# A change to a kernel

A Trainium2 kernel in Tile. Each change is traced through the code before it is run; then its result is given, and at the end why.

## The inputs

From the reference program:

~~~python
kernel_name = 'mk_adaln_d2_jaxref_r4_f5d11f'
~~~

The reference program's inputs, by name, type and shape:

~~~text
L0_attn_x: float32 [8, 512, 256]
L0_attn_norm_w: float32 [256]
L0_attn_Wq: float32 [256, 256]
L0_attn_Wk: float32 [256, 256]
L0_attn_Wv: float32 [256, 256]
L0_attn_Wqf: float32 [16, 16]
L0_attn_Wkf: float32 [16, 16]
L0_attn_Wout: float32 [512, 256]
L0_ffn_W_r: float32 [256, 256]
L0_ffn_W_k: float32 [256, 256]
L0_ffn_W_v: float32 [256, 256]
L0_ffn_mu_r: float32 [256]
L0_ffn_mu_k: float32 [256]
L0_c: float32 [8, 256]
L0_wmod: float32 [256, 1536]
L1_attn_w_qkv: float32 [256, 768]
L1_attn_w_proj: float32 [256, 256]
L1_attn_b_proj: float32 [256]
L1_ffn_w1_w: float32 [1024, 256]
L1_ffn_w1_s: float32 [1024]
L1_ffn_w2_w: float32 [1024, 256]
L1_ffn_w2_s: float32 [1024]
L1_ffn_h1_w: float32 [1024, 1024]
L1_ffn_h1_s: float32 [1024]
L1_ffn_h2_w: float32 [1024, 1024]
L1_ffn_h2_s: float32 [1024]
L1_ffn_w3_w: float32 [256, 1024]
L1_ffn_w3_s: float32 [256]
L1_c: float32 [8, 256]
L1_wmod: float32 [256, 1536]
~~~

## The kernel

This version passes the check below. Parts that the changes do not touch are left out, as marked.

~~~python
from contextlib import ExitStack
import concourse.bass as bass
import concourse.tile as tile
from concourse import mybir
from concourse.masks import make_identity
from concourse._compat import with_exitstack
FP = mybir.dt.float32
BF = mybir.dt.bfloat16
FR = mybir.dt.float32r
I32 = mybir.dt.int32
AF = mybir.ActivationFunctionType
ALU = mybir.AluOpType
AX = mybir.AxisListType
PSUM = bass.MemoryType.PSUM
P = 128
B, T, D = 8, 512, 256
H, HD = 16, 16
NTB = T // P
NC = D // P
# ... lines 20 to 23 left out
BIG = 3.0e38
PAD = (24, 32)
def bcast(ap, shape, axis):
    return ap.unsqueeze(axis).to_broadcast(list(shape))
@with_exitstack
def adaln_two_layers_kernel(ctx: ExitStack, tc: tile.TileContext, t, out):
    nc = tc.nc
    const = ctx.enter_context(tc.tile_pool(name="const", bufs=1))
    def load(pool, name, shape, src, eng=None):
# ... lines 33 to 46 stand in the diff
    nc.vector.memset(eps5, 1e-5)
    eps6 = const.tile([P, 1], FP, name="eps6", tag="eps6")
    nc.vector.memset(eps6, 1e-6)
    one = const.tile([P, 1], FP, name="one", tag="one")
    nc.vector.memset(one, 1.0)
    half = const.tile([P, 2], FP, name="half", tag="half")
    nc.vector.memset(half, 0.0)
# ... lines 54 to 109 stand in the diff
        mv = pool.tile([P, NTB, 2], FP, name="mv", tag="mv", bufs=2)
        sd = pool.tile([P, NTB], FP, name="sd", tag="sd", bufs=2)
        rstd = pool.tile([P, NTB], FP, name="rstd", tag="rstd", bufs=2)
        xn = pool.tile([P, NTB, D], FP, name="xn", tag="xn", bufs=bufs)
        for j in range(NTB):
            nc.vector.bn_stats(st[:, j, :], x[:, j, :])
            nc.vector.bn_aggr(mv[:, j, :], st[:, j, :])
        nc.scalar.activation(sd, mv[:, :, 1], AF.Sqrt, bias=eps5)
        nc.vector.reciprocal(rstd, sd)
        for j in range(NTB):
            nc.vector.tensor_scalar(
                xn[:, j, :], x[:, j, :], mv[:, j, 0:1], rstd[:, j : j + 1], ALU.subtract, ALU.mult
            )
        return xn
    def transposed(psum, src, put):
        for c in range(NC):
            ps = psum.tile([P, T], FP, name="mm", tag="mm")
            for j in range(NTB):
                nc.tensor.transpose(ps[:, j * P : (j + 1) * P], src[:, j, c * P : (c + 1) * P], ident)
            put(c, ps)
    def project(psum, w, col, src):
        ps = psum.tile([P, T], FP, name="mm", tag="mm")
        n = w.shape[1]
        for k in range(n):
            nc.tensor.matmul(
                ps, w[:, k, col : col + P], src[:, k, :T], start=(k == 0), stop=(k == n - 1)
            )
        return ps
    def project_rows(psum, src, w, put, col=0):
        n = w.shape[1]
        for j in range(0, NTB, 2):
            ps = psum.tile([P, 2, D], FP, name="mm", tag="mm")
            for i in range(2):
                for k in range(n):
                    nc.tensor.matmul(
                        ps[:, i, :],
                        src[:, k, (j + i) * P : (j + i + 1) * P],
                        w[:, k, col : col + D],
# ... lines 148 to 151 left out
    def mod_rows(pool, b, first, n, bufs=2):
        bc = pool.tile([P, n, D], FP, name="bc", tag="bc", bufs=bufs)
        nc.sync.dma_start(out=bc, in_=mod_dram[b, first : first + n, :].partition_broadcast(P))
        return bc
    def split(parts, src, rest=None):
        nc.vector.tensor_copy(parts[0], src)
        (rest or nc.vector).tensor_tensor(parts[1], src, parts[0].bitcast(FP), ALU.subtract)
    with ExitStack() as lctx:
        wp = lctx.enter_context(tc.tile_pool(name="w0", bufs=1))
        tok = lctx.enter_context(tc.tile_pool(name="tok0", bufs=1))
        fm = lctx.enter_context(tc.tile_pool(name="fm0", bufs=1))
        atp = lctx.enter_context(tc.tile_pool(name="at0", bufs=2))
        sc = lctx.enter_context(tc.tile_pool(name="sc0", bufs=3, space=PSUM))
        mm = lctx.enter_context(tc.tile_pool(name="mm0", bufs=2, space=PSUM))
        only0 = ExitStack()
# ... lines 167 to 172 stand in the diff
            nc.sync.dma_start(out=w, in_=t[name].rearrange("(k p) n -> p k n", p=P))
# ... lines 174 to 194 stand in the diff
            first, later = wmask[h0 : h0 + 64, 0, :], wmask[h0 : h0 + 64, 1, :]
            nc.gpsimd.affine_select(
                out=first, in_=first, pattern=[[-1, P]], compare_op=ALU.is_ge, fill=-1e30, base=0, channel_multiplier=1
            )
            nc.gpsimd.affine_select(
                out=later, in_=later, pattern=[[-1, P]], compare_op=ALU.is_ge, fill=-1e30, base=WIN, channel_multiplier=1
            )
            nc.gpsimd.affine_select(
                out=later, in_=later, pattern=[[1, P]], compare_op=ALU.is_ge, fill=-1e30, base=0, channel_multiplier=-1
            )
        hot = wp.tile([P, 2], FP, name="hot", tag="hot")
        for e in range(2):
            nc.vector.tensor_reduce(hot[:, e : e + 1], ident[:, 16 * (1 - e) :: 32], AX.X, ALU.add)
        hot2 = wp.tile([P, 2], FP, name="hot2", tag="hot2")
        nc.vector.tensor_scalar(hot2, hot, 2.0, None, ALU.mult)
        maxima = wp.tile([P, 8, P + 16], FP, name="maxima", tag="maxima")
# ... lines 211 to 217 stand in the diff
        def when(time, what):
            plan.append((min(time, END0) + STEP0 * max(time - END0, 0.0), len(plan), what))
# ... lines 220 to 226 stand in the diff
            nc.scalar.activation(held["r"], held["r"], AF.Exp, scale=-0.5)
        def better(held, var, add):
            r, v = held["r"], tok.tile([P, NTB], FP, name="rt", tag="rt", bufs=2)
            nc.vector.scalar_tensor_tensor(v, var, add, r, ALU.add, ALU.mult)
            nc.vector.tensor_tensor(v, v, r, ALU.mult)
            nc.vector.tensor_scalar(v, v, -0.5, 1.5, ALU.mult, ALU.add)
            nc.vector.tensor_tensor(r, r, v, ALU.mult)
        def normed(when, x, first, at_root, last, name, by_act=True):
            held = {}
            def stats(j):
                if j == 0:
                    held["st"] = tok.tile([P, NTB, 6], FP, name="st", tag="st", bufs=2)
                    held["mv"] = tok.tile([P, NTB, 2], FP, name="mv", tag="mv", bufs=2)
                nc.vector.bn_stats(held["st"][:, j, :], x()[:, j, :])
                nc.vector.bn_aggr(held["mv"][:, j, :], held["st"][:, j, :])
            def spread():
                better(held, held["mv"][:, :, 1], 1e-5)
                off = held["off"] = tok.tile([P, NTB], FP, name="off", tag="off", bufs=2)
                nc.vector.scalar_tensor_tensor(off, held["mv"][:, :, 0], -1.0, held["r"], ALU.mult, ALU.mult)
            def norm(j):
                if j == 0:
                    held["x"] = tok.tile([P, NTB, D], FP, name=name, tag=name)
                dst, src = held["x"][:, j, :], x()[:, j, :]
                r, off = held["r"][:, j : j + 1], held["off"][:, j : j + 1]
                if by_act:
                    nc.scalar.activation(dst, src, AF.Identity, bias=off, scale=r)
                else:
                    nc.vector.tensor_scalar(dst, src, r, off, ALU.mult, ALU.add)
            for j in range(NTB):
                when(first[j], lambda j=j: stats(j))
                when(last[j], lambda j=j: norm(j))
            when(at_root, lambda: root(held, held["mv"][:, :, 1], eps5))
            when(at_root + 0.25, spread)
            return held
        def prepare(b):
# ... lines 262 to 271 stand in the diff
                [t0 - 21.3 + 0.3 * j for j in range(NTB)],
# ... lines 273 to 283 stand in the diff
                else:
                    nc.gpsimd.tensor_tensor(x, x, h, ALU.add)
            for i, at in enumerate((-16.5, -15.8, -11.9, -11.2)):
                when(t0 + at, lambda i=i: modulated(i))
            rms = {}
            def squares(j):
                if j == 0:
                    rms["ss"] = tok.tile([P, NTB], FP, name="ss", tag="ss", bufs=2)
                junk = tok.tile([P, T], BF, name="junk", tag="junk", bufs=2)[:, :D]
                nc.vector.tensor_tensor_reduce(
                    junk, ln["x"][:, j, :], ln["x"][:, j, :], 1.0 / D, 0.0, ALU.mult, ALU.add, rms["ss"][:, j : j + 1]
# ... lines 295 to 300 stand in the diff
            when(t0 - 13.7, lambda: root(rms, rms["ss"], eps6))
            when(t0 - 13.4, lambda: better(rms, rms["ss"], 1e-6))
            when(t0 - 12.6, scaled)
            def by_features(c):
                ps = held["hT", c] = mm.tile([P, T], FP, name="mm", tag="mm")
                for j in range(NTB):
                    nc.tensor.transpose(ps[:, j * P : (j + 1) * P], held["hr"][:, j, c * P : (c + 1) * P], ident)
            def kept_features(c):
                if c == 0:
                    hTs[b] = fm.tile([P, NC, T], FP, name="hT", tag="hT")
                nc.scalar.copy(hTs[b][:, c, :], held.pop(("hT", c)))
# ... lines 312 to 314 left out
            def projected(c, which):
                if which == "m":
                    ps = mm.tile([P, T], FP, name="mm", tag="mm")
                    nc.tensor.matmul(ps, wqk, held["q", c], start=True, stop=True)
                else:
                    ps = project(mm, wq if which == "q" else wk, c * P, hTs[b])
                held[which, c, "ps"] = ps
            def whole(c):
                held["q", c] = tok.tile([P, T], FP, name="qf", tag="flat", bufs=2)
                nc.vector.tensor_copy(held["q", c], held["q", c, "ps"])
            def apart(c, which, e):
                if e == 0:
                    ready[b, c, which] = fm.tile(
# ... lines 328 to 333 stand in the diff
                    AF.Identity,
                    bias=0.0 if bias is None else bias[:, e : e + 1],
                    scale=half[:, e : e + 1],
                )
            for c, which, at, *then in (
                (0, "q", -7.5, -4.5, -4.1), (0, "k", -6.5, -6.0, -5.75), (0, "m", -3.3, -3.05, -2.8),
                (1, "q", 4.85, 5.95, 7.4), (1, "k", 5.85, 6.2, 6.45), (1, "m", 7.5, 7.8, 8.1),
            ):
                when(t0 + at, lambda c=c, which=which: projected(c, which))
                if which == "q":
                    when(t0 + at + 0.5, lambda c=c: whole(c))
                for e in range(2):
                    when(t0 + then[e], lambda c=c, which=which, e=e: apart(c, which, e))
            def values_of(j):
                ps = held["v", j] = mm.tile([P, 2, D], FP, name="mm", tag="mm")
                for i in range(2):
                    for k in range(NC):
                        nc.tensor.matmul(
                            ps[:, i, :],
                            hTs[b][:, k, (j + i) * P : (j + i + 1) * P],
                            wv[:, k, :],
                            start=(k == 0),
                            stop=(k == NC - 1),
                        )
            def kept_values(j, e):
                vo, vs = vones[b % 2], vswap[b % 2]
                if e is None:
                    nc.scalar.copy(
                        vo[:, j : j + 2, :, 0:HD], held["v", j].rearrange("p j (h d) -> p j h d", d=HD)
                    )
                else:
# ... lines 365 to 371 stand in the diff
        def lin_scores(m, e, bank, p, ps):
            k, qm = ready[m // 2, m % 2, "k"], ready[m // 2, m % 2, "m"]
            o, mats = 0, []
            for kb in ((0,), (1,), (2, 3))[bank]:
                n = T - kb * P
                for i in range(2):
                    r = slice(64 * p + 32 * i, 64 * p + 32 * i + 32)
                    mats.append(
# ... lines 380 to 385 left out
            def post():
                at = ats[m, e, bank, p] = atp.tile(
# ... lines 388 to 390 left out
                for o0 in ((0,), (0,), (0, 256))[bank]:
                    d = at[:, :, o0 : o0 + P]
                    nc.gpsimd.affine_select(
                        out=d, in_=d, pattern=[[0, 2], [1, P]], compare_op=ALU.is_ge, fill=0.0,
# ... lines 395 to 397 left out
        def win_scores(m, h, p, ps):
            q, k = ready[m // 2, m % 2, "q"], ready[m // 2, m % 2, "k"]
            mats, posts = [], []
            for ii in range(4):
                for i in range(2):
                    for e in range(2):
# ... lines 404 to 406 left out
                        mats.append(
# ... lines 408 to 413 left out
                for i in range(2):
                    def post(i=i, ii=ii, blk=4 * h + ii):
                        junk = tok.tile([P, T], BF, name="junk", tag="junk", bufs=2)[:, :P]
                        col = 64 * p + 32 * i + 16
                        nc.vector.tensor_tensor_reduce(
                            junk, ps[:, i, ii * P : (ii + 1) * P], wmask[:, int(blk > 0), :], -1.0, BIG,
                            ALU.add, ALU.min, maxima[:, blk, col : col + 1],
                        )
                    posts.append(post)
            return mats, posts
        def shifted(m, e):
            b, c = m // 2, m % 2
            ps = sums["A", e] = mm.tile([P, T], FP, name="mm", tag="mm")
            here = slice(64 * e, 64 * e + 64)
            for i in range(8):
                nc.tensor.transpose(
                    ps[:, 64 * i : 64 * i + 64], maxima[here, i, 16 * e : 16 * e + P], ident[here, here]
                )
        def kept_shifted(m, e):
            qs = ready[m, "qs", e] = fm.tile([P, T], FP, name="qs", tag="qs", bufs=2)
            nc.vector.tensor_tensor(qs, sums["A", e], ready[m // 2, m % 2, "q"][:, e, :], ALU.add)
        def win_weights(m, h, p, ps):
            k = ready[m // 2, m % 2, "k"]
            mats = []
            for jj in range(4):
                j = 4 * h + jj
                n = min(P, T - 64 * j)
                for i in range(2):
                    for e in range(2):
                        r = slice(64 * p + 32 * i, 64 * p + 32 * i + 32)
                        mats.append(
                            lambda i=i, e=e, jj=jj, j=j, n=n, r=r: nc.tensor.matmul(
                                ps[64 * e : 64 * e + 64, i, jj * P : jj * P + n],
                                k[r, e, 64 * j : 64 * j + 64], ready[m, "qs", e][r, 64 * j : 64 * j + n],
# ... lines 448 to 450 left out
            def post():
                at = aws[m, h, p] = rp.tile([P, 2, T], FP, name="aw", tag="aw", bufs=4)
                n = T if h == 0 else T - 64
                nc.scalar.activation(at[:, :, :n], ps[:, :, :n], AF.Exp, scale=0.25)
                for e in range(2):
                    d = at[64 * e : 64 * e + 64].rearrange("p i (j q) -> p (i j) q", q=P)
                    cuts = [(d[:, :, :64], 1)]
                    if h == 0:
                        cuts.append((d[:, :, 64:], -1))
                    else:
                        cuts += [(d[:, 4 * i : 4 * i + 3, 64:], -1) for i in range(2)]
                    for d, sign in cuts:
                        nc.gpsimd.affine_select(
                            out=d, in_=d, pattern=[[0, d.shape[1]], [sign, 64]], compare_op=ALU.is_ge, fill=0.0,
# ... lines 465 to 468 left out
        def step(s):
            m, i = divmod(s, 10)
            todo = []
            if i in (0, 2, 4, 5, 7, 9):
                if m < 2 * B:
                    e, bank = divmod((0, 2, 4, 5, 7, 9).index(i), 3)
                    for p in range(2):
                        todo.append(lin_scores(m, e, bank, p, sc.tile([P, 2, T], FP, name="sc", tag="sc")))
            else:
                h, p = divmod((1, 3, 6, 8).index(i), 2)
                if m > 0:
                    todo.append(win_weights(m - 1, h, 1 - p, sc.tile([P, 2, T], FP, name="sc", tag="sc")))
                if m < 2 * B:
                    todo.append(win_scores(m, h, p, sc.tile([P, 2, T], FP, name="sc", tag="sc")))
            n = max([len(x) for x, _ in todo], default=0)
            w = 4 if n == 16 else 2
            for a in range(0, n, w):
                for mats, _ in todo:
                    for f in mats[a : a + w]:
                        f()
            posts = [f for _, posts in todo for f in posts]
# ... lines 490 to 493 left out
        def lin_values(m, e):
            b, c = divmod(m, 2)
            sums[m, e] = mm.tile([P, T], FP, name="mm", tag="mm")
            for kb in range(NTB):
                bank, o = ((0, 0), (1, 0), (2, 0), (2, 256))[kb]
                for g in range(NG):
                    nc.tensor.matmul(
                        sums[m, e][32 * g : 32 * g + 32, kb * P : T],
                        vones[b % 2][:, kb, c * 8 + 2 * g + e, :],
                        ats[m, e, bank, g // 2][:, g % 2, o : o + T - kb * P],
# ... lines 504 to 506 left out
        def win_values(m):
            b, c = divmod(m, 2)
            for e in range(2):
                sums[m, 2 + e] = mm.tile([P, T], FP, name="mm", tag="mm")
            for j in range(8):
                w = min(P, T - 64 * j)
                for e in range(2):
                    here = slice(64 * e, 64 * e + 64)
                    for g in range(NG):
                        v = (
                            vones[b % 2][here, j // 2, c * 8 + 2 * g + e, :]
                            if j % 2 == e
                            else vswap[b % 2][here, j // 2, c * 4 + g, :]
                        )
                        nc.tensor.matmul(
                            sums[m, 2 + e][32 * g : 32 * g + 32, 64 * j : 64 * j + w],
                            v,
                            aws[m, j // 4, g // 2][here, g % 2, (j % 4) * P : (j % 4) * P + w],
# ... lines 525 to 528 left out
        def kept_sums(m, i):
            ys = tok.tile([P, T], FP, name="ys", tag="ys", bufs=3)
            nc.scalar.copy(ys, sums[m, i])
            sums[m, i] = ys
        def by_tokens(m, i):
            ps = mm.tile([P, NTB, NG, 32], FP, name="mm", tag="mm")
            for j in range(NTB):
                nc.tensor.transpose(ps[:, j].rearrange("p g d -> p (g d)"), sums[m, i][:, j * P : (j + 1) * P], ident)
            sums[m, i] = ps
        def normalized(m, i):
            b, c = divmod(m, 2)
            e, n = i % 2, 2 * (i // 2) + c
            if e == 0:
                rows[b, n] = tok.tile([P, NTB, P], FP, name="rows", tag="rows", bufs=2)
            ps = sums.pop((m, i))
            rz = tok.tile([P, NTB, NG], FP, name="rz", tag="rz", bufs=2)
            if i < 2:
                nc.vector.tensor_scalar(rz, ps[:, :, :, HD], 1e-6, None, ALU.add)
# ... lines 547 to 549 left out
            nc.vector.tensor_tensor(
                rows[b, n].rearrange("p j (g e d) -> p j g e d", e=2, d=HD)[:, :, :, e, :],
                ps[:, :, :, 0:HD],
                bcast(rz, [P, NTB, NG, HD], 3),
                ALU.mult,
            )
        def finish(b):
            t0 = 20 * b
            held = {}
            def scaled_weights(i):
                bc = rp.tile([P, 1, D], FP, name="br", tag="br")
                nc.sync.dma_start(out=bc, in_=mod_dram[b, 2 + i : 3 + i, :].partition_broadcast(P))
                w, n = ((wout, 4), (wfv, 2))[i]
                held["w", i] = rp.tile([P, n, D], FP, name=f"ws{i}", tag=("xr", "ws1")[i])
                nc.gpsimd.tensor_tensor(held["w", i], w, bcast(bc[:, 0, :], [P, n, D], 1), ALU.mult)
            when(t0 + 26.0, lambda: scaled_weights(0))
            when(t0 + 41.2, lambda: scaled_weights(1))
            def features(c):
                ps = held["c", c] = mm.tile([P, T], FP, name="mm", tag="mm")
                for j in range(NTB):
                    nc.tensor.transpose(ps[:, j * P : (j + 1) * P], rows[b, c][:, j, :], ident)
            def kept_features(c):
                held["cat", c] = (rp if c else fm).tile([P, T], FP, name=f"cat{c}", tag=f"cat{c}", bufs=1 if c else 2)
                nc.scalar.copy(held["cat", c], held.pop(("c", c)))
            for c, at in enumerate((13.95, 23.95, 24.4, 34.4)):
                when(t0 + at, lambda c=c: features(c))
                when(t0 + at + 0.15, lambda c=c: kept_features(c))
            def token_product(key, w, n, src, j, i):
                if i == 0:
                    held[key] = mm.tile([P, 2, D], FP, name="mm", tag="mm")
                for k in range(n):
                    nc.tensor.matmul(
                        held[key][:, i, :],
                        src(k)[:, (j + i) * P : (j + i + 1) * P],
# ... lines 584 to 587 left out
            def added(j):
                x = xs0[b]
                nc.vector.tensor_tensor(x[:, j : j + 2, :], x[:, j : j + 2, :], held.pop("o"), ALU.add)
# ... lines 591 to 594 left out
            ln = normed(
                when,
                lambda: xs0[b],
                [t0 + i for i in (35.6, 35.8, 36.28, 36.29)],
                t0 + (36.5 if b < B - 1 else 37.0),
                [t0 + (37.4 if b < B - 1 else 37.6) + 0.15 * j for j in range(NTB)],
                "hr",
                b == B - 1,
            )
            def by_features(c):
                ps = held["hT", c] = mm.tile([P, T], FP, name="mm", tag="mm")
                for j in range(NTB):
                    nc.tensor.transpose(ps[:, j * P : (j + 1) * P], ln["x"][:, j, c * P : (c + 1) * P], ident)
            def modulated(c):
                if c == 0:
                    held["h"] = rp.tile([P, NC, T + 1], FP, name="hf", tag="hf")
                    nc.vector.memset(held["h"][:, :, 0:1], 0.0)
                nc.scalar.activation(
# ... lines 613 to 615 left out
                    bias=modf[:, 0, c, b : b + 1],
                    scale=modf[:, 1, c, b : b + 1],
# ... lines 618 to 621 left out
            def mixed(i, c):
                h = held["h"]
                if i == 0:
                    held["df"] = rp.tile([P, NC, T], FP, name="df", tag="df")
                    nc.gpsimd.tensor_tensor(held["df"], h[:, :, 1:], h[:, :, :T], ALU.subtract)
                    return
                name, mu = (None, ("xk", muk), ("xr", mur))[i]
                if c == 0:
                    held[name] = rp.tile([P, NC, T], FP, name=name, tag=name)
                nc.vector.scalar_tensor_tensor(
                    held[name][:, c, :], held["df"][:, c, :], mu[:, c : c + 1], h[:, c, :T], ALU.mult, ALU.add
# ... lines 633 to 636 left out
            def keys(c):
                held["k", c] = project(mm, wfk, c * P, held["xk"])
            def squared(c):
                if c == 0:
                    held["ka"] = rp.tile([P, NC, T], FP, name="ka", tag="df")
                ps = held.pop(("k", c))
                if b < B - 1:
                    relu = tok.tile([P, T], FP, name="relu", tag="rot")
                else:
                    relu = rp.tile([P, 2, T], FP, name="relu", tag="aw", bufs=4)[:, 0, :]
                nc.scalar.activation(relu, ps, AF.Relu)
                nc.vector.tensor_tensor(held["ka"][:, c, :], ps, relu, ALU.mult)
# ... lines 649 to 651 left out
            def gate(j):
                if j == 0:
                    held["rg"] = rp.tile([P, NTB, D], FP, name="rg", tag="xk")
                nc.scalar.activation(held["rg"][:, j : j + 2, :], held.pop("r"), AF.Exp, scale=-1.0)
            def gate_of(i):
                if i == 0:
                    nc.scalar.activation(held["rg"], held["rg"], AF.Ln, bias=one)
# ... lines 659 to 662 left out
            for j, at in ((0, 44.5), (2, 45.4)):
                for i in range(2):
                    when(t0 + at + 0.2 * i, lambda j=j, i=i: token_product("r", wr, NC, lambda k: held["xr"][:, k, :], j, i))
                when(t0 + at + 0.45, lambda j=j: gate(j))
            def out_of(j, i):
                x = xs0[b]
                if i == 0:
                    r = held["rg"][:, j : j + 2, :]
                    nc.vector.tensor_tensor(r, r, held.pop("o"), ALU.mult)
                else:
                    nc.gpsimd.tensor_tensor(
                        x[:, j : j + 2, :], x[:, j : j + 2, :], held["rg"][:, j : j + 2, :], ALU.add
# ... lines 675 to 682 left out
        for s in range(20 * B + 9):
# ... lines 684 to 686 left out
        for m in range(2 * B):
            t0 = 10 * m
            when(t0 + 9.45, lambda m=m: shifted(m, 0))
            when(t0 + 9.5, lambda m=m: shifted(m, 1))
            for e in range(2):
                when(t0 + 6.45 + 5 * e, lambda m=m, e=e: lin_values(m, e))
                when(t0 + 6.8 + 5 * e, lambda m=m, e=e: kept_sums(m, e))
                when(t0 + 7.4 + 5 * e, lambda m=m, e=e: by_tokens(m, e))
                when(t0 + 7.7 + 5 * e, lambda m=m, e=e: normalized(m, e))
                when(t0 + 9.75 + 0.1 * e, lambda m=m, e=e: kept_shifted(m, e))
                when(t0 + 20.95 + 0.1 * e, lambda m=m, e=e: kept_sums(m, 2 + e))
# ... lines 698 to 703 stand in the diff
        got1 = {}
        def bring(i):
            if i == 0:
                got1["wqkv"] = wp.tile([P, NC, 3 * D], FP, name="wqkv", tag="wqkv")
                nc.sync.dma_start(out=got1["wqkv"], in_=t["L1_attn_w_qkv"].rearrange("(k p) n -> p k n", p=P))
            elif i == 1:
                got1["rope"] = fm.tile([P, 2, T], FP, name="rope", tag="qm", bufs=2)
                nc.sync.dma_start(out=got1["rope"][:, 0, :], in_=t["rope_cos"])
                nc.sync.dma_start(out=got1["rope"][:, 1, :], in_=t["rope_sin"])
            elif i == 2:
# ... lines 714 to 716 left out
                nc.gpsimd.affine_select(
                    out=diag, in_=diag, pattern=[[-1, P]], compare_op=ALU.is_ge, fill=-4e9, base=0, channel_multiplier=1
                )
            elif i == 3:
                home = [rp.tile([P, 2, T], FP, name="home", tag="aw", bufs=4) for _ in range(2)]
                got1["wproj"], wps[0] = (home[0][:, i, :].rearrange("p (k n) -> p k n", k=NC) for i in range(2))
                got1["bproj"], got1["bc"] = (home[1][:, 0, i * D : (i + 1) * D] for i in range(2))
                nc.sync.dma_start(out=got1["wproj"], in_=w_proj)
                nc.sync.dma_start(out=got1["bproj"], in_=t["L1_attn_b_proj"].partition_broadcast(P))
                nc.sync.dma_start(out=got1["bc"], in_=mod_dram[0, 4, :].partition_broadcast(P))
            else:
                only0.close()
                fpool = got1["ffn"] = ctx.enter_context(tc.tile_pool(name="ffn_w", bufs=1, side="right"))
                lp = got1["lp"] = only1.enter_context(tc.tile_pool(name="only1", bufs=1, side="right"))
                got1["wproj"] = load(lp, "wproj", [P, NC, D], w_proj)
                got1["bproj"] = load(lp, "bproj", [P, D], t["L1_attn_b_proj"].partition_broadcast(P))
# ... lines 733 to 736 left out
                for name in ("w1_s_cols", "w2_s_cols", "h1_s_cols", "h2_s_cols"):
                    full[name] = load(fpool, name, [P, NF], t[name])
                full["w3_s"] = load(fpool, "w3_s", [P, D], t["L1_ffn_w3_s"].partition_broadcast(P))
# ... lines 740 to 743 left out
        only1, full = ExitStack(), {}
        for i, at in enumerate((146.2, 150.0, 157.0, 171.5)):
            when(at, lambda i=i: bring(i))
        when1(48.2, lambda: bring(4))
        for i, name in enumerate(("w1T", "w2T")):
# ... lines 749 to 757 left out
        def look(m):
            raw = looks[m] = got1["lp"].tile([P, 1024], FP, name="raw", tag="raw")
            nc.sync.dma_start(out=raw.rearrange("p (k n) -> p k n", k=raws[m].shape[1]), in_=raws[m])
# ... lines 761 to 767 left out
        def looked():
            worst = got1["lp"].tile([P, 1], FP, name="worst", tag="worst")
            nc.vector.tensor_reduce(worst, full["low"], AX.X, ALU.max)
            ps = mm.tile([P, T], FP, name="mm", tag="mm")
# ... lines 772 to 775 left out
        def prepare1(b):
            t0 = 24 * b
            def fetch():
                xs1[b] = tok.tile([P, NTB, D], FP, name="x", tag="x", bufs=4)
# ... lines 780 to 786 left out
            in_time(begin, fetch)
            ln = normed(
# ... lines 789 to 796 left out
            def fold(i):
                if i == 0:
                    held["bc"] = mod_rows(got1["lp"], b, 4, 1, 2)[:, 0, :] if b else got1["bc"]
                    if b:
                        wps[b] = got1["ffn"].tile([P, NC, D], FP, name="wps", tag="wps", bufs=2)
                elif i == 1:
                    bc = held["bc"]
                    nc.gpsimd.tensor_tensor(wps[b], got1["wproj"], bcast(bc, [P, NC, D], 1), ALU.mult)
                    nc.gpsimd.tensor_tensor(bc, bc, got1["bproj"], ALU.mult)
                else:
                    h = xs1[b][:, 2 * i - 4 : 2 * i - 2, :]
                    nc.gpsimd.tensor_tensor(h, h, bcast(held["bc"], [P, 2, D], 1), ALU.add)
# ... lines 809 to 813 left out
            def by_features(c):
                ps = mm.tile([P, T], FP, name="mm", tag="mm")
                for j in range(NTB):
                    nc.tensor.transpose(ps[:, j * P : (j + 1) * P], ln["x"][:, j, c * P : (c + 1) * P], ident)
                held["hT", c] = ps
            def modulated(c):
                if c == 0:
                    home = (fm, "qm", 2) if b == 1 else ((fm, "hT", 1), (tok, "hr", 1))[b % 2]
                    hT1[b] = home[0].tile([P, NC, T], FP, name="hT", tag=home[1], bufs=home[2])
                nc.scalar.activation(
# ... lines 824 to 826 left out
                    bias=modf[:, 2, c, b : b + 1],
                    scale=modf[:, 3, c, b : b + 1],
                )
            for c, at in enumerate(((148.38, 149.4), (168.65, 168.95), (t0 - 24.55, t0 - 18.55))[min(b, 2)]):
                in_time(at, lambda c=c: by_features(c))
                in_time(at + (0.12, 0.45, 0.2, 0.45)[min(b, 3)], lambda c=c: modulated(c))
            def rotation(c, which, in_time, at, then, turn, last):
                got = {}
                def projected(k):
                    if k == 0:
                        got["ps"] = mm.tile([P, T], FP, name="mm", tag="mm")
                    col = (D if which == "k" else 0) + c * P
                    nc.tensor.matmul(
                        got["ps"], got1["wqkv"][:, k, col : col + P], hT1[b][:, k, :], start=(k == 0), stop=(k == NC - 1)
                    )
                def copied():
                    got["flat"] = tok.tile([P, T], FP, name="flat", tag="flat", bufs=2)
                    nc.scalar.copy(got["flat"], got["ps"])
                def swapped():
                    got["rot"] = tok.tile([P, T], FP, name="rot", tag="rot")
                    nc.vector.stream_shuffle(got["rot"], got["flat"], swap)
                def rotated(i):
                    flat, rot = got["flat"], got["rot"]
                    dst, m1, op = ((rot, got1["rope"][:, 1, :], ALU.mult), (flat, got1["rope"][:, 0, :], ALU.mult), (flat, rot, ALU.add))[i]
                    nc.gpsimd.tensor_tensor(dst, dst, m1, op)
                def apart(e):
                    if e == 0:
                        ready1[b, c, which] = fm.tile(
                            [P, 2, T], FP, name=which, tag="q" + which, bufs=3 if which == "k" else 2
                        )
                    nc.scalar.activation(
                        ready1[b, c, which][:, e, :],
                        got["flat"],
                        AF.Identity,
                        bias=hot[:, e : e + 1] if which == "k" else 0.0,
                        scale=half[:, e : e + 1],
# ... lines 863 to 871 left out
            for c, which, at, begin, then, turn, last in (
# ... lines 873 to 876 left out
            ):
                if b == 0:
                    rotation(c, which, when, (begin, begin), then, turn, last)
                else:
# ... lines 881 to 883 left out
                    rotation(c, which, when1, (at, at + (0.05 if near else 1)), at + (0.5 if near else 1.6), turn, (at + 5.3, at + 6.1))
            def values_of(j, i):
                if i == 0:
                    held["v"] = mm.tile([P, 2, D], FP, name="mm", tag="mm")
# ... lines 888 to 895 left out
            def kept_values(j):
                ps = held.pop("v")
                nc.scalar.copy(vones[b % 2][:, j : j + 2, :, 0:HD], ps.rearrange("p j (h d) -> p j h d", d=HD))
# ... lines 899 to 904 left out
        def scores(n, step):
# ... lines 906 to 908 left out
            ps = sc.tile([P, 2, T], FP, name="sc", tag="sc")
            o, mats, posts = 0, [], []
            for qb in ((3,), (2,), (1, 0))[bank]:
                m = (qb + 1) * P
                for i, g in enumerate(gs):
# ... lines 914 to 922 left out
                    def post(i=i, g=g, qb=qb, m=m, o=o):
                        col = 32 * g + 16
                        junk = tok.tile([P, T], BF, name="junk", tag="junk", bufs=2)
                        nc.vector.tensor_tensor_reduce(
# ... lines 927 to 931 left out
                            ALU.add,
                            ALU.min,
                            maxima[:, NTB * e + qb, col : col + 1],
# ... lines 935 to 942 left out
            ps = mm.tile([P, T], FP, name="mm", tag="mm")
# ... lines 944 to 952 left out
        def weights(n, step):
# ... lines 954 to 957 left out
            ps = sc.tile([P, 2, T], FP, name="sc", tag="sc")
# ... lines 959 to 988 left out
            yss[n] = mm.tile([P, T], FP, name="mm", tag="mm")
# ... lines 990 to 1004 left out
            ps = mm.tile([P, NTB, NG, 32], FP, name="mm", tag="mm")
# ... lines 1006 to 1011 left out
                rows1[b, c] = tok.tile([P, NTB, P], FP, name="rows", tag="rows", bufs=2)
# ... lines 1013 to 1097 left out
        t0 = 24 * B
# ... lines 1099 to 1111 left out
        def modulated8(c):
            if c == 0:
                held8["h"] = fm.tile([P, NC, T], FP, name="hT", tag="hT")
            nc.scalar.activation(
# ... lines 1116 to 1118 left out
                bias=modf[:, 4, c, 0:1],
# ... lines 1120 to 1128 left out
            ps = held8[f] = sc.tile([P, 2, T], FP, name="sc", tag="sc")
# ... lines 1130 to 1151 left out
        for f, at in enumerate((200.0, 200.6, 203.7, 209.6, 211.0, 214.0, 215.0, 216.0)):
# ... lines 1153 to 1159 left out
    def feed_forward(exact):
        with ExitStack() as fctx:
# ... lines 1162 to 1166 left out
            tok = fctx.enter_context(tc.tile_pool(name=f"tok2{exact}", bufs=2 if exact else 1))
            if exact:
                tok.tile([P, PAD[1]], FP, name="pad1", tag="pad1", bufs=1)
            hp = fctx.enter_context(tc.tile_pool(name=f"hw{exact}", bufs=1 if exact else 3))
            mm = fctx.enter_context(tc.tile_pool(name=f"mm2{exact}", bufs=8, space=PSUM))
            if exact:
                h1 = hp.tile([P, NF, DH], FR, name="h1", tag="h1")
                for dst, name in ((h1, "h1T"), (h2, "h2T")):
                    src = t[name].rearrange("(k p) n -> p k n", p=P)
# ... lines 1176 to 1195 left out
            def times(name, n, col, parts):
                ps = mm.tile([P, T], FP, name="mm", tag="mm")
                if exact:
                    w, col = full[name], col
                else:
# ... lines 1201 to 1204 left out
                    col = 0
# ... lines 1206 to 1228 left out
            for b in range(B):
# ... lines 1230 to 1232 left out
                bc = mod_rows(tok, b, 5, 1, 2 if exact else 1)
# ... lines 1234 to 1258 left out
                    ps = mm.tile([P, 2, D], FP, name="mm", tag="mm")
# ... lines 1260 to 1340 left out
~~~

## The check

Each version is built for the chip and then run in the instruction-level simulator with its race detector on. The run must end, and the outputs must be finite and agree with the reference within bounds. A version can fail by a data race, a semaphore race, a deadlock, NaN or inf, wrong values, a read of memory that it has not written, or a refusal by the build. The simulator fills memory that was never written with NaN and refuses most reads of bytes that still belong to an earlier tile. Tile gives a tile its slot at its first write; tiles of one tag take their slots in the order in which the code first writes them, while other ready work may be reordered; a deadlock over slots is found when the kernel is built. The race detector takes semaphore waits and drains, with what follows from them, as order. Queue order serves between TensorE's matmuls and transposes, except in the row-tile case below; on another engine it does not order a compute instruction's write after an earlier compute instruction's read, whatever the distance. It also counts as data races, when nothing orders them, two engines on one PSUM bank and 32-partition quadrant, reads included; two matmuls from different row tiles of one tiling mode into one bank and quadrant; and two Pool instructions in which different Q7 cores both read or both write the same 16 partitions, the cores being counted from each operand's start partition. A wait on an engine's compute instruction covers its earlier compute instructions. Most reads of SBUF or PSUM bytes last written under another tensor's name are refused, padding included.

## Change 1, to the kernel above

~~~diff
--- before.py
+++ after.py
@@ -33,14 +33,6 @@
         dst = pool.tile(list(shape), FP, name=name, tag=name)
         (eng or nc.sync).dma_start(out=dst, in_=src)
         return dst
-    ini = ExitStack()
-    ipool = ini.enter_context(tc.tile_pool(name="ini", bufs=1, side="right"))
-    c_sb, wm_sb = [], []
-    for layer in range(2):
-        c_sb.append(load(ipool, f"c{layer}", [P, NC, B], t[f"L{layer}_cT"].rearrange("(k p) b -> p k b", p=P)))
-        wm_sb.append(
-            load(ipool, f"wm{layer}", [P, NC, 6 * D], t[f"L{layer}_wmod"].rearrange("(k p) n -> p k n", p=P))
-        )
     ident = const.tile([P, P], FP, name="ident", tag="ident")
     make_identity(nc, ident)
     eps5 = const.tile([P, 1], FP, name="eps5", tag="eps5")
@@ -54,56 +46,9 @@
     for g in range(NG):
         nc.vector.memset(half[32 * g : 32 * g + 16, 0:1], 1.0)
     nc.vector.tensor_scalar(half[:, 1:2], half[:, 0:1], -1.0, 1.0, ALU.mult, ALU.add)
-    mod = ipool.tile([B, 6, D], FP, name="mod", tag="mod")
     dram = ctx.enter_context(tc.tile_pool(name="dram", bufs=1, space=bass.MemoryType.DRAM))
     mod_dram = dram.tile([B, 6, D], FP, name="mod_dram", tag="mod_dram")
     modf = const.tile([P, 6, NC, B], FP, name="modf", tag="modf")
-    with tc.tile_pool(name="ps_ini", bufs=4, space=PSUM) as psi:
-        def clamp(dst, src):
-            neg = ipool.tile([B, D], FP, name="neg", tag="neg", bufs=2)
-            sgn = ipool.tile([B, D], FP, name="sgn", tag="sgn", bufs=2)
-            val = ipool.tile([B, D], FP, name="val", tag="val", bufs=2)
-            nc.vector.tensor_copy(val, src)
-            nc.vector.tensor_scalar(neg, val, -1.0, 0.25, ALU.mult, ALU.max)
-            nc.vector.tensor_tensor(neg, neg, val, ALU.max)
-            nc.vector.tensor_scalar(sgn, val, 0.0, 2.0, ALU.is_ge, ALU.mult)
-            nc.vector.scalar_tensor_tensor(dst, sgn, -1.0, neg, ALU.add, ALU.mult)
-        sT = []
-        for layer in range(2):
-            s = ipool.tile([P, NC, B], FP, name=f"s{layer}", tag=f"s{layer}")
-            nc.scalar.activation(s, c_sb[layer], AF.Silu)
-            sT.append(s)
-        def rows(layer, v):
-            ps = psi.tile([P, 512], FP, name="psi", tag="psi")
-            for k in range(NC):
-                nc.tensor.matmul(
-                    ps[:B, :D],
-                    sT[layer][:, k, :],
-                    wm_sb[layer][:, k, v * D : (v + 1) * D],
-                    start=(k == 0),
-                    stop=(k == NC - 1),
-                )
-            return ps[:B, :D]
-        nc.vector.tensor_scalar_add(mod[:, 0, :], rows(0, 1), 1.0)
-        nc.vector.tensor_copy(mod[:, 1, :], rows(0, 0))
-        for i, (layer, v) in enumerate(((0, 2), (0, 5), (1, 2), (1, 5))):
-            clamp(mod[:, 2 + i, :], rows(layer, v))
-        psf = psi.tile([P, 512], FP, name="psf", tag="psf", bufs=1)
-        psf = psf[:, : 6 * NC * B].rearrange("p (v c b) -> p v c b", v=6, c=NC)
-        for i, (layer, v) in enumerate(((0, 3), (0, 4), (1, 0), (1, 1), (1, 3), (1, 4))):
-            for c in range(NC):
-                for k in range(NC):
-                    nc.tensor.matmul(
-                        psf[:, i, c, :],
-                        wm_sb[layer][:, k, v * D + c * P : v * D + (c + 1) * P],
-                        sT[layer][:, k, :],
-                        start=(k == 0),
-                        stop=(k == NC - 1),
-                    )
-        for i in range(6):
-            nc.vector.tensor_scalar_add(modf[:, i], psf[:, i], float(i % 2))
-        nc.sync.dma_start(out=mod_dram, in_=mod)
-    ini.close()
     x_mid = dram.tile([B, T, D], FP, name="x_mid", tag="x_mid")
     def layernorm(pool, x, bufs=2):
         st = pool.tile([P, NTB, 6], FP, name="st", tag="st", bufs=2)
@@ -167,6 +112,20 @@
         rp = only0.enter_context(tc.tile_pool(name="only0", bufs=1, side="right"))
         def weight(name, n=NC, cols=D):
             return load(rp, name, [P, n, cols], t[name].rearrange("(k p) n -> p k n", p=P))
+        xs0, sT, wm = {}, [], []
+        cs = [load(const, f"c{i}", [P, NC, B], t[f"L{i}_cT"].rearrange("(k p) b -> p k b", p=P)) for i in range(2)]
+        xs0[0] = tok.tile([P, NTB, D], FP, name="x", tag="x", bufs=4)
+        nc.sync.dma_start(out=xs0[0], in_=t["L0_attn_x"][0].rearrange("(j p) d -> p j d", p=P))
+        for layer in range(2):
+            home = (lambda: atp.tile([P, 2, T], FP, name="wm", tag="at0", bufs=4)) if layer == 0 else (
+                lambda: rp.tile([P, 2, T], FP, name="wm", tag="aw", bufs=4)
+            )
+            wm.append([home() for _ in range(3)])
+        def load_wm(layer):
+            for i, w in enumerate(wm[layer]):
+                src = t[f"L{layer}_wmod"].rearrange("(k p) n -> p k n", p=P)
+                nc.sync.dma_start(out=w, in_=src[:, :, i * T : (i + 1) * T])
+        load_wm(0)
         wqkv0 = wp.tile([P, NC, 3 * D], FP, name="wqkv", tag="wqkv")
         wq, wk, wv = (wqkv0[:, :, i * D : (i + 1) * D] for i in range(3))
         for w, name in ((wq, "L0_attn_Wq"), (wk, "L0_attn_Wk"), (wv, "L0_attn_Wv")):
@@ -174,21 +133,87 @@
         wqf = load(rp, "wqf", [P, P], t["Wqf_blocks"])
         wkf = load(rp, "wkf", [P, P], t["Wkf_blocks"])
         normw = load(rp, "normw", [P, NC], t["norm_w_cols"])
+        load_wm(1)
         wout = weight("L0_attn_Wout", 4)
         wr, wfk, wfv = weight("W_rT"), weight("W_kT"), weight("W_vT")
         mur = load(rp, "mur", [P, NC], t["mu_r_cols"])
         muk = load(rp, "muk", [P, NC], t["mu_k_cols"])
-        for w in (wq, wk, wv):
-            for k in range(NC):
-                nc.gpsimd.tensor_scalar(w[:, k, :], w[:, k, :], normw[:, k : k + 1], None, ALU.mult)
         wqk = wp.tile([P, P], FP, name="wqk", tag="wqk")
         wT = [rp.tile([P, P], FP, name=f"wT{i}", tag=f"wT{i}") for i in range(2)]
-        ps = mm.tile([P, T], FP, name="mm", tag="mm")
-        for i, w in enumerate((wqf, wkf)):
-            nc.tensor.transpose(ps[:, i * P : (i + 1) * P], w, ident)
-            nc.vector.tensor_copy(wT[i], ps[:, i * P : (i + 1) * P])
-        nc.tensor.matmul(ps[:, 2 * P : 3 * P], wT[0], wT[1], start=True, stop=True)
-        nc.vector.tensor_copy(wqk, ps[:, 2 * P : 3 * P])
+        def folded(i):
+            if i == 0:
+                ps = got0["wqk"] = mm.tile([P, T], FP, name="mm", tag="mm")
+                for j, w in enumerate((wqf, wkf)):
+                    nc.tensor.transpose(ps[:, j * P : (j + 1) * P], w, ident)
+                return
+            ps = got0["wqk"]
+            if i == 1:
+                for j in range(2):
+                    nc.vector.tensor_copy(wT[j], ps[:, j * P : (j + 1) * P])
+                nc.tensor.matmul(ps[:, 2 * P : 3 * P], wT[0], wT[1], start=True, stop=True)
+            else:
+                nc.vector.tensor_copy(wqk, ps[:, 2 * P : 3 * P])
+        got0 = {}
+        for layer in range(2):
+            silu = const.tile([P, NC, B], FP, name=f"s{layer}", tag=f"s{layer}")
+            nc.scalar.activation(silu, cs[layer], AF.Silu)
+            sT.append(silu)
+        s_all = rp.tile([P, NC, T], FP, name="sall", tag="xr")[:, :, :P]
+        nc.scalar.activation(s_all, bcast(cs[0][:, :, 0], [P, NC, P], 2), AF.Silu)
+        mod_a = rp.tile([P, 2, T], FP, name="mod", tag="aw", bufs=4)[:B].rearrange("p i (j d) -> p (i j) d", d=D)
+        mod_b = rp.tile([P, NC, T], FP, name="mod", tag="df")[:B, 0, :]
+        clamps = rp.tile([P, NC, T], FP, name="clamps", tag="xk")
+        def clamp(dst, src):
+            p, n = src.shape
+            neg, sgn = clamps[:p, 0, :n], clamps[:p, 1, :n]
+            nc.vector.tensor_scalar(neg, src, -1.0, 0.25, ALU.mult, ALU.max)
+            nc.vector.tensor_tensor(neg, neg, src, ALU.max)
+            nc.vector.tensor_scalar(sgn, src, 0.0, 2.0, ALU.is_ge, ALU.mult)
+            nc.vector.scalar_tensor_tensor(dst, sgn, -1.0, neg, ALU.add, ALU.mult)
+        def mod_product(ps, weights, layer, col, n):
+            w, o = wm[layer][col // T], col % T
+            for k in range(NC):
+                nc.tensor.matmul(ps, weights[:, k, :], w[:, k, o : o + n], start=(k == 0), stop=(k == NC - 1))
+        def on_every_row():
+            ps = got0["bc"] = sc.tile([P, 2, T], FP, name="sc", tag="sc")
+            for o, v in ((D, 1), (0, 0)):
+                mod_product(ps[:, 0, o : o + D], s_all, 0, v * D, D)
+            mod_product(ps[:, 1, :D], s_all, 0, 2 * D, D)
+        def by_batches(layer):
+            if layer == 0:
+                ps = got0["rows"] = sc.tile([P, 2, T], FP, name="sc", tag="sc")
+                mod_product(ps[:B, 0, :], sT[0], 0, 0, T)
+                ps = ps[:B, 1, :]
+            else:
+                ps = got0["rows"] = mm.tile([P, T], FP, name="mm", tag="mm")
+                ps = ps[:B]
+            for i, v in enumerate((2, 5)):
+                mod_product(ps[:, i * D : (i + 1) * D], sT[layer], layer, v * D, D)
+        def kept_batches(layer, i=1):
+            ps = got0["rows"]
+            if i == 0:
+                nc.vector.tensor_scalar_add(mod_a[:, 0, :], ps[:B, 0, D:], 1.0)
+                nc.vector.tensor_copy(mod_a[:, 1, :], ps[:B, 0, :D])
+            elif layer == 0:
+                clamp(mod_a[:, 2:4, :].rearrange("p v d -> p (v d)"), ps[:B, 1, :])
+                nc.sync.dma_start(out=mod_dram[:, 0:4, :], in_=mod_a)
+            else:
+                clamp(mod_b, ps[:B])
+                nc.sync.dma_start(out=mod_dram[:, 4:6, :], in_=mod_b.rearrange("p (v d) -> p v d", d=D))
+        def mod_features(i):
+            if i == 0:
+                got0["f"] = sc.tile([P, 2, T], FP, name="sc", tag="sc")
+            psf = got0["f"][:, 0, : 6 * NC * B].rearrange("p (v c b) -> p v c b", v=6, c=NC)
+            layer, v = ((0, 3), (0, 4), (1, 0), (1, 1), (1, 3), (1, 4))[i]
+            for c in range(NC):
+                w, o = wm[layer][v // 2], v % 2 * D + c * P
+                for k in range(NC):
+                    nc.tensor.matmul(
+                        psf[:, i, c, :], w[:, k, o : o + P], sT[layer][:, k, :], start=(k == 0), stop=(k == NC - 1)
+                    )
+            if i == 5:
+                for i in range(6):
+                    nc.vector.tensor_scalar_add(modf[:, i], psf[:, i], float(i % 2))
         wmask = rp.tile([P, 2, P], FP, name="wmask", tag="wmask")
         nc.gpsimd.memset(wmask, 0.0)
         for h0 in (0, 64):
@@ -211,7 +236,11 @@
         nc.gpsimd.memset(maxima, 0.0)
         vones = [wp.tile([P, NTB, H, 32], FP, name=f"vo{i}", tag=f"vo{i}") for i in range(2)]
         vswap = [rp.tile([P, NTB, H // 2, 32], FP, name=f"vs{i}", tag=f"vs{i}") for i in range(2)]
-        for v in vones + vswap:
+        nc.gpsimd.memset(vones[0], 1.0)
+        for w in (wq, wk, wv):
+            for k in range(NC):
+                nc.gpsimd.tensor_scalar(w[:, k, :], w[:, k, :], normw[:, k : k + 1], None, ALU.mult)
+        for v in (vswap[0], vones[1], vswap[1]):
             nc.gpsimd.memset(v, 1.0)
         plan = []
         END0, END1, STEP0, STEP1 = 20 * B + 9.0, 9.0, 0.8, 0.603
@@ -220,7 +249,7 @@
         def when1(time, what):
             slow = min(max(time, 0.0), END1)
             plan.append((20 * B + 0.6 + slow + STEP1 * (time - slow), len(plan), what))
-        xs0, hTs, ready, ats, aws, sums, rows = {}, {}, {}, {}, {}, {}, {}
+        hTs, ready, ats, aws, sums, rows = {}, {}, {}, {}, {}, {}
         def root(held, var, add):
             held["r"] = tok.tile([P, NTB], FP, name="rr", tag="rr", bufs=4)
             nc.scalar.activation(held["r"], var, AF.Ln, bias=add)
@@ -262,10 +291,13 @@
             t0 = 20 * b
             held = {}
             def fetch():
+                if b == 0:
+                    got0["ga"] = held["bc"] = rp.tile([P, 3, D], FP, name="bc", tag="bc")
+                    return
                 xs0[b] = tok.tile([P, NTB, D], FP, name="x", tag="x", bufs=4)
                 nc.sync.dma_start(out=xs0[b], in_=t["L0_attn_x"][b].rearrange("(j p) d -> p j d", p=P))
                 held["bc"] = mod_rows(rp, b, 0, 3, 1)
-            when(t0 - 24.5, fetch)
+            when(t0 - (22.7 if b == 1 else 24.5), fetch)
             ln = normed(
                 when,
                 lambda: xs0[b],
@@ -273,11 +305,18 @@
                 t0 - 20.25,
                 [t0 - 17.85 + 0.4 * j for j in range(NTB)],
                 "h",
+                b > 0,
             )
             row = lambda i: bcast(held["bc"][:, i, :], [P, NTB, D], 1)
             def modulated(i):
                 h, x = ln["x"], xs0[b]
-                if i < 2:
+                if b == 0 and i < 2:
+                    m = bcast(got0["bc"][:, 0, D - i * D : 2 * D - i * D], [P, NTB, D], 1)
+                    if i == 0:
+                        nc.vector.scalar_tensor_tensor(h, m, 1.0, h, ALU.add, ALU.mult)
+                    else:
+                        nc.vector.tensor_tensor(h, h, m, ALU.add)
+                elif i < 2:
                     nc.gpsimd.tensor_tensor(h, h, row(i), (ALU.mult, ALU.add)[i])
                 elif i == 2:
                     nc.gpsimd.tensor_tensor(h, h, row(2), ALU.mult)
@@ -295,6 +334,12 @@
                 )
             def scaled():
                 held["hr"] = tok.tile([P, NTB, D], FP, name="hr", tag="hr")
+                if b == 0:
+                    for j in range(NTB):
+                        nc.vector.tensor_scalar(
+                            held["hr"][:, j, :], ln["x"][:, j, :], rms["r"][:, j : j + 1], None, ALU.mult
+                        )
+                    return
                 nc.gpsimd.tensor_tensor(held["hr"], ln["x"], bcast(rms["r"], [P, NTB, D], 2), ALU.mult)
             for j in range(NTB):
                 when(t0 - 14.4 + 0.15 * j, lambda j=j: squares(j))
@@ -328,6 +373,11 @@
                         [P, 2, T], FP, name="q" + which, tag="q" + which, bufs=3 if which == "k" else 2
                     )
                 bias = {"q": None, "k": hot, "m": hot2}[which]
+                if b == 0 and c == 0 and which == "m":
+                    nc.vector.tensor_scalar(
+                        ready[b, c, which][:, e, :], held["m", c, "ps"], half[:, e : e + 1], bias[:, e : e + 1], ALU.mult, ALU.add
+                    )
+                    return
                 nc.scalar.activation(
                     ready[b, c, which][:, e, :],
                     held["q", c] if which == "q" else held[which, c, "ps"],
@@ -365,7 +415,7 @@
                     here, there = slice(64 * e, 64 * e + 64), slice(64 - 64 * e, 128 - 64 * e)
                     src = vo[there, j : j + 2].rearrange("p j (q e) d -> p j q e d", e=2)
                     nc.vector.tensor_copy(vs[here, j : j + 2, :, 0:HD], src[:, :, :, e, 0:HD])
-            for j, at in ((0, -2.3), (2, -1.5)):
+            for j, at in ((0, -2.3), (2, -1.5)) if b else ((0, 0.4), (2, 1.4)):
                 when(t0 + at, lambda j=j: values_of(j))
                 for e, then in ((None, at + 0.5), (0, 4.3 + 0.1 * j), (1, 4.7 + 0.1 * j)):
                     when(t0 + then, lambda j=j, e=e: kept_values(j, e))
@@ -698,6 +748,17 @@
                 when(t0 + (22.95, 23.4)[e], lambda m=m, e=e: by_tokens(m, 2 + e))
                 when(t0 + (23.15, 23.6)[e], lambda m=m, e=e: normalized(m, 2 + e))
             when(t0 + 20.45, lambda m=m: win_values(m))
+        when(-22.0, on_every_row)
+        when(-21.9, lambda: by_batches(0))
+        for i, at in enumerate((-14.2, -13.65, -12.1)):
+            when(at, lambda i=i: folded(i))
+        when(-12.0, lambda: kept_batches(0, 0))
+        when(-2.75, lambda: kept_batches(0))
+        for i, at in enumerate((-21.8, -21.7, -10.3, -6.4, -2.7, -2.6)):
+            when(at, lambda i=i: mod_features(i))
+        when(-11.95, lambda: clamp(got0["ga"][:, 2, :], got0["bc"][:, 1, :D]))
+        when(2.4, lambda: by_batches(1))
+        when(2.6, lambda: kept_batches(1))
         for b in range(B):
             prepare(b)
             finish(b)
~~~

### Trace

**Step 1. The hunks, in order.**
- The `ini` pool and its loads `c_sb`, `wm_sb` go.
- The block that built `mod`, `modf` and `mod_dram` in `ps_ini` goes. `mod_dram` and `modf` stay declared.
- The first `x` tile, `cs` (in `const`), `wm[0]` (tag `at0`, three of four) and `wm[1]` (tag `aw`, three of four) arrive, with `load_wm`.
- `folded`, `s_all` (tag `xr`), `mod_a` (`aw`), `mod_b` (`df`), `clamps` (`xk`), `on_every_row`, `by_batches`, `kept_batches` and `mod_features` arrive, using `sc` and `mm` PSUM tiles.
- The `normw` fold moves behind `memset(vones[0])`.
- Batch 0 takes its own branch in `fetch`, and DVE paths for norm, the first two modulation steps, `scaled` and, at c = 0, the `m` half of `apart`. Its values move to 0.4 and 1.4.
- Thirteen plan entries are added.

**Step 2. Do the weight tiles cover every column asked for?** `src[:, :, i * T : (i + 1) * T]` with T=512 and i=0..2 covers 1536 = 6*D. In `mod_product`, column v*D gives w[0] offset 0 for v=0, w[0] offset 256 for v=1, w[1] offset 0 for v=2 and w[2] offset 256 for v=5. In `mod_features`, `wm[layer][v // 2]` with `v % 2 * D + c * P` gives w[1] at 256 and 384 for v=3, and w[2] at 0 and 128 for v=4. v=0 and v=1 use w[0]. All indices agree with the removed code.

**Step 3. PSUM banks.** An `sc` tile is 4 KiB, two banks, so three take six; `mm` takes two more, eight in all. `got0["bc"]` is written at -22.0, `rows` at -21.9 and `f` from -21.8: three slots, three tiles. Last reads are -11.95, -2.75 and -2.6. Steps use `sc` afterwards, if `step(s)` is planned at s; that loop body is left out. No holder waits for a later `sc` tile, so no slot cycle forms here.

**Step 4. Accumulation bits.** Several groups share bank 0 of `bc`: columns 256..511, then 0..255. The Trainium skill's PSUM page says `first_mm` clears bits of the whole bank but not data. Each group has k=0 start, k=1 stop and finishes before the next starts, so no partial sum loses its bit. `psf` has 6*2*8=96 columns in one bank, with twelve groups of two matmuls, each closed before the next. The 8-row outputs are read only as `[:B]`. Every contraction uses all 128 partitions, so no row tiles differ.

**Step 5. Batch 0 modulation values.** `s_all` holds silu of column 0 repeated 128 times, so every output row is batch 0. For i=0 the slice is 256:512 (v=1), and `(m + 1) * h` matches the former `rows(0, 1) + 1`. For i=1 the slice is 0:256 (v=0) and is added. Both are DVE operations with one PSUM tensor input, which is legal. The moments -16.5 and -15.8 come after -22.0.

**Step 6. Is row 2 of `ga` written before it is read?** `fetch` at -24.5 only makes the tile. `modulated(2)` at -11.9 reads `row(2)` on Pool, from SBUF. `clamp(got0["ga"][:, 2, :], got0["bc"][:, 1, :D])` stands at -11.95, so its write is earlier in the code. Rows 0 and 1 stay NaN, but `if b == 0 and i < 2` keeps them unread. The tag `bc` has one buffer; batch 1 wants it at 20-22.7=-2.7, behind that read.

**Step 7. `mod_dram`.** Rows 0:4 leave at -2.75. Batch 1 reads rows 0:3 at about -2.7, later in plan order, so Tile sees write then read. Rows 2 and 3 are read by `scaled_weights` at 26 and 41.2. Rows 4:6 leave at 2.6 and are first visibly read at 157. `mod_a` is [8, 4, 256]: entries 0 and 1 are written at -12.0, and 2:4 by the clamp before the DMA. `mod_b` is [8, 512], rearranged to [8, 2, 256]. Shapes agree.

**Step 8. `clamp` itself.** `neg` = max(-x, 0.25), then max with x. `sgn` is 2 or 0, and (sgn-1)*neg is the old formula. Uses have (p, n) = (128, 256), (8, 512) and (8, 512), all inside [P, 2, 512]. Dropping the copy `val` leaves two operations with PSUM beside SBUF, one PSUM tensor each.

**Step 9. Can borrowed slots deadlock?** Tag `aw`: three weights and `mod_a` fill four slots. The first attention use is `win_weights(0, ...)` at step 11, and the last weight read is `by_batches(1)` at 2.4. Tag `at0`: readers of `wm[0]` end at -21.7, before step 0. The tag and count in `atp.tile` for scores are left out and cannot be compared with bufs=4. `xr` is free before 26, `df` and `xk` before the FFN of batch 0, whose exact times are left out but whose normalisation starts at 35.6. Each borrower's last read is earlier than the next first write.

**Step 10. `mm`, two slots.** `folded` holds one from -14.2 to -12.1. Feature transposes of batch 0 have times left out, but they need `scaled` at -12.6. Even if both preceded -12.1, `folded(2)` depends only on `folded(1)`, so the slot comes free. Later, values hold 0.4–0.9 and 1.4–1.9, and `by_batches(1)` holds 2.4–2.6. The next printed `mm` is at 4.85.

**Step 11. Does anything read batch 0's values too early?** `kept_values(j, None)` runs at 0.9 and 1.9; the swap copies at 4.3..4.9; `lin_values(0, 0)` at 6.45. `vones` and `vswap` are memset before the plan runs. The `normw` fold also precedes every projection, the first being at -7.5.

**Step 12. `folded` and `apart`.** The transposes are read into `wT`, then the matmul writes columns 256..383 of that same bank; Tile serialises same-bank pairs of two engines. `wqk` is filled at -12.1 and used at -3.3. The DVE `apart` computes ps*half+hot2, as the activation did, after `ready` is allocated for e=0.

**Step 13. `modf` and statistics.** `modf` is written at -2.6, after features 4 and 5, and its printed readers lie in `finish` and layer 1. `xs0[0]` is written by its DMA before -21.3, and the later `xs0` reset is removed. The batch 0 norm is src*r+off on DVE, the same value as Identity.

**Step 14. Space.** `const` gains four tiles of 64 bytes, 256 bytes per partition. All other new tiles reuse existing tags. The whole total cannot be formed.

**Step 15. Weighing.** No fault was met. The riskiest new access is Pool's read of `ga` row 2, closed by the clamp at -11.95; next is batch 1's DRAM read, closed by -2.75 before -2.7. Left over are the unseen `at0` declaration and 256 bytes of space. The forecast is that the version passes.

Verdict before the run: it passes the check (chance of passing: 83 in 100).

### Result

The version passed the check.

## Why change 1 passed

A near version produced NaN or inf:

~~~text
NonfiniteError: mod_dram_78 has 98304 nan elements, 100%
~~~

From that version to this one:

~~~diff
--- before.py
+++ after.py
@@ -298,5 +298,5 @@
                 nc.sync.dma_start(out=xs0[b], in_=t["L0_attn_x"][b].rearrange("(j p) d -> p j d", p=P))
                 held["bc"] = mod_rows(rp, b, 0, 3, 1)
-            when(t0 - 24.5, fetch)
+            when(t0 - (22.7 if b == 1 else 24.5), fetch)
             ln = normed(
                 when,
~~~

The easiest place to break is batch 1's read of the modulation rows. The old code ran `nc.sync.dma_start(out=mod_dram, in_=mod)` in the prologue, before the plan was built. Now rows 0:4 are written only by `kept_batches(0)`, planned at -2.75. Batch 1's `fetch` calls `mod_rows(rp, b, 0, 3, 1)`, which reads rows 0:3.

The line `when(t0 - (22.7 if b == 1 else 24.5), fetch)` puts that call at 20 - 22.7 = -2.7, just behind the write. The near version had 20 - 24.5 = -4.5, ahead of it, and differs in nothing else. Its message counts 98304 NaN elements in `mod_dram_78`: 128 × 3 × 256, exactly this broadcast read, all of it unwritten.

Tile orders a read after a write that the code issued earlier; it cannot wait for one issued later. That rule comes from the language's dependency tracking and from the plan's times; the plan's sort is in left-out lines, and the two runs agree with it. Batch 0 needs no such read: its `fetch` only makes the tile, and `on_every_row` supplies its rows. Batch 2 reads at 40 - 24.5 = 15.5, after the write.

On a chip. No chip run of this version is shown, and a pass in the simulator leaves that open.

The trace in hindsight. The forecast was right. Step 7 decided it: -2.75 for the write, -2.7 for batch 1's read.

Step 1 is false in "Thirteen plan entries": the last hunk adds 2 + 3 + 2 + 6 + 1 + 2 = 16. Step 8 is false in "leaves two operations with PSUM beside SBUF": three operations read `src`, and only the `tensor_tensor` pairs it with an SBUF input. Step 7 is false in "first visibly read at 157": the read of `mod_dram[0, 4, :]` is in `bring(3)`, planned at 171.5, while 157.0 belongs to `bring(2)`; either time is far behind the write at 2.6.

Steps 3, 9, 10 and 14 rested on left-out lines: the loop that calls `step`, the other `at0` allocation, batch 0's transpose times, and the space total. The pass settles in the build and simulator that slots and space suffice.

To carry over. When a DRAM write moves from a prologue into a time-ordered plan, compute the planned time of each reader, batch by batch, and check that the first comes after the write of its rows.
